# A change to a kernel

A Trainium2 kernel in raw Bass. Each change is traced through the code before it is run; then its result is given, and at the end why.

## The inputs

From the reference program:

~~~python
kernel_name = 'mk_xattn_ffn_d1_seqx_r8_4f8848'
~~~

The reference program's inputs, by name, type and shape:

~~~text
x: float32 [4, 256, 256]
ctx_1024: float32 [4, 256, 128]
L0_xattn_in_proj_w: float32 [256, 128]
L0_xattn_conv_w: float32 [256, 4]
L0_xattn_conv_b: float32 [256]
L0_xattn_x_proj_w: float32 [40, 256]
L0_xattn_dt_proj_w: float32 [256, 8]
L0_xattn_dt_proj_b: float32 [256]
L0_xattn_A_log: float32 [256, 16]
L0_xattn_D: float32 [256]
L0_ffn_sw1: float32 [2, 256, 176]
L0_ffn_sb1: float32 [2, 176]
L0_ffn_sw2: float32 [2, 176, 256]
L0_ffn_sb2: float32 [2, 256]
L0_ffn_rw1: float32 [32, 256, 176]
L0_ffn_rb1: float32 [32, 176]
L0_ffn_rw2: float32 [32, 176, 256]
L0_ffn_rb2: float32 [32, 256]
L0_ffn_router_w: float32 [256, 32]
L0_ffn_router_b: float32 [32]
~~~

## The kernel

This version passes the check below.

~~~python
from contextlib import ExitStack
import concourse.bass as bass
from concourse import mybir
F32 = mybir.dt.float32
F32R = mybir.dt.float32r
BF16 = mybir.dt.bfloat16
ALU = mybir.AluOpType
ACT = mybir.ActivationFunctionType
AX = mybir.AxisListType
P = 128
B, L, DX = 4, 256, 256
DC_IN = 128
KD = DX // P
NS, DR, KC = 16, 8, 4
NR, NSH, HID, TOPK = 32, 2, 176, 6
NT_S = -(-NSH * HID // P)
NT_R = NR * HID // P
NT = NT_S + NT_R
PAIRS = [[0, 1], [2]] + [[t, t + 1] for t in range(NT_S, NT, 2)]
NP = len(PAIRS)
NPR = NT_R // 2
NC = NS // 2
NBC = 3 * 2 * NS
NXA = NBC + DR
EPS = 1e-5
LOWEST = -3.0e38
HUGE = 3.0e38
WCH = 4
NW = -(-NT // WCH)
PAR = {}
_at = 0
for _name, _n in (("win", DX), ("cw", KD * KC), ("cb", KD), ("xall", KD * NXA), ("dtw", DX), ("dtb", KD),
                  ("alog", KD * NS), ("dd", KD), ("rw", KD * NR), ("rb", NR), ("b1", NT), ("ident", P)):
    PAR[_name] = (_at, _at + _n)
    _at += _n
NPAR = _at
NPAR_EARLY = PAR["cb"][1]
TURN_AT = 1
SKEW = 3
RING = 6
B2_AT = 4
UNITS = []
for _c in range(NC):
    UNITS += [(("B", _c), 2 * _c), (("C", _c), 2 * _c + 1)]
    for _k in range(KD):
        _u = 2 * _c + _k
        UNITS += [(("decay", _c, _k), max(_u - 1, 0)), (("bu", _c, _k), _u), (("scan", _c, _k), _u),
                  (("prod", _c, _k), _u), (("fold", _c, _k), _u)]
ZGATE = [("stats", 2), ("rs1", 3), ("nb1", 4), ("zz", 5), ("ez1", 6), ("ez2", 7), ("ez3", 8), ("zmul", 10)]
BACK = [("yfold", 16), ("x1", 17), ("mean", 18), ("centre", 19), ("var", 20), ("r2", 20), ("norm", 20), ("logits", 21),
        ("xh", 21), ("xl", 21), ("top", 21), ("ex", 22), ("gates", 22)]
THIS = UNITS + ZGATE + BACK
NEXT = [("xin", 14), ("cv0", 15), ("taps", 16), ("econv", 17), ("uclip", 17), ("usig", 18), ("u", 19), ("xall", 20),
        ("dtl", 21), ("split", 21), ("dt", 21), ("sp", 22), ("delta", 23)]
BEHIND = ("mean", "logits", "xall", "dt")
HEAD = [(n, 0) for n in ("xin", "cv0", "taps", "econv", "uclip", "usig", "u", "xall", "dtl", "dt", "split", "sp", "delta")]
for _c in range(NC):
    HEAD += [(("B", _c), 0)]
    HEAD += [(("decay", _c, _k), 0) for _k in range(KD)] + [(("bu", _c, _k), 0) for _k in range(KD)]
    HEAD += [(n, 0) for n in ((), ("stats",), ("rs1", "nb1"), ("zz",), ("ez1",), ("ez2",), ("ez3",), ("zmul",))[_c]]
    HEAD += [(("scan", _c, _k), 0) for _k in range(KD)]
    HEAD += [(("C", _c), 0)] + [(("prod", _c, _k), 0) for _k in range(KD)] + [(("piece", _c), 0)]
    HEAD += [(("sum", _c - 1), 0)] if _c else []
HEAD += [("rest", 0), ("xin", 1), ("cv0", 1), (("sum", NC - 1), 0), ("x1", 0), ("taps", 1), ("mean", 0), ("centre", 0),
         ("econv", 1), ("uclip", 1), ("usig", 1), ("var", 0), ("r2", 0), ("norm", 0), ("u", 1), ("xh", 0), ("logits", 0),
         ("xl", 0), ("top", 0), ("ex", 0), ("gates", 0)]
OPEN = [[("xall", 1), ("dtl", 1), ("split", 1)], [("dt", 1), ("sp", 1), ("delta", 1)],
        [(n, 1) for q in range(SKEW) for n, at in THIS if at == q]]
SPLIT = []
BIG = 2.0 ** 63
def xattn_ffn_kernel(nc: bass.Bass, xT_d, xr_d, ctx_d, par_d, small_d, w1_d, w2_d, selg_d, selbc_d, out_d):
    ctx = ExitStack()
    with ctx:
        def sb(name, shape, dt=F32):
            return ctx.enter_context(nc.sbuf_tensor(name, shape, dt))
        def ps(name, shape, dt=F32):
            return ctx.enter_context(nc.psum_tensor(name, shape, dt))
        def sem(name):
            return ctx.enter_context(nc.semaphore(name))
        xr = sb("xr", [P, B, KD, DX])
        ctxT = sb("ctxT", [P, B, L])
        par = sb("par", [P, NPAR])
        small = sb("small", [NR + NSH, DX])
        w1h = sb("w1h", [P, NT, KD * P], F32R)
        w1l = sb("w1l", [P, NT, KD * P], F32R)
        w2 = sb("w2", [P, RING, 2, DX])
        w2l = sb("w2l", [P, 4, 2, DX], F32R)
        w2h = sb("w2h", [P, 4, 2, DX], F32R)
        selg = sb("selg", [3 * NR, NT_R, P], BF16)
        selbc = sb("selbc", [3 * 2 * NS, 2 * NS], BF16)
        def pv(name):
            return par[:, PAR[name][0]:PAR[name][1]]
        win, cb, dtb, dd, rb, b1, ident = (pv(n) for n in ("win", "cb", "dtb", "dd", "rb", "b1", "ident"))
        xall = pv("xall").rearrange("p (k m) -> p k m", k=KD)
        cw = pv("cw").rearrange("p (k m) -> p k m", k=KD)
        rw = pv("rw").rearrange("p (k m) -> p k m", k=KD)
        dtw = pv("dtw")[NBC:NXA, :]
        b2x = small[:]
        identb = sb("identb", [P, P], BF16)
        meanw = sb("meanw", [P, P])
        aneg = sb("aneg", [P, KD * NS])
        epsc = sb("epsc", [P, 1])
        st6 = sb("st6", [P, KD, 6])
        mv = sb("mv", [P, KD, 2])
        rs1 = sb("rs1", [P, KD])
        nb1 = sb("nb1", [P, KD])
        cv = sb("cv", [P, KD, L])
        e1 = sb("e1", [P, KD, L])
        rec = sb("rec", [P, KD, L])
        u = sb("u", [P, KD, L])
        bcs = sb("bcs", [96, L], BF16)
        delta = sb("delta", [P, KD, L])
        du = sb("du", [P, KD, L])
        sz = sb("sz", [P, KD, L])
        dA = sb("dA", [P, KD, 2 * L])
        bu = sb("bu", [P, KD, 2 * L])
        pr = sb("pr", [P, KD, 2 * L])
        ya = sb("ya", [P, KD, 2 * L])
        x1 = sb("x1", [P, 2, KD, L])
        bcr, bcm, dtl = bu[0:96, 0, 0:L], bu[0:96, 1, 0:L // 2].bitcast(BF16), rec[NBC:NXA, 0, :]
        v, sp, ez = rec, e1, cv
        y = pr[:, :, 0:L]
        xc, xs, sq = ya[:, :, 0:L], ya[:, :, L:2 * L], y
        r2, n1, n2 = pr[:, 0, L:2 * L], pr[:, 1, L:2 * L], pr[:, 0, 0:L]
        xh = sb("xh", [P, 2, KD, L], F32R)
        xl = sb("xl", [P, 2, KD, L], F32R)
        lg = sb("lg", [P, 2, NR + 2])
        m8 = sb("m8", [P, 2, 8])
        nm = sb("nm", [P, 2])
        sink = sb("sink", [P, 1])
        rep = sb("rep", [P, 2, NR + 2])
        ex = sb("ex", [P, 2, NR])
        mask = sb("mask", [P, 2, NR])
        em = sb("em", [P, 2, NR])
        sm = sb("sm", [P, 2])
        rsm = sb("rsm", [P, 2])
        g34 = sb("g34", [P, 2, NR + NSH])
        gr = sb("gr", [P, 2, NR])
        g3 = sb("g3", [P, 2, 3, NR], BF16)
        gst = sb("gst", [3 * NR, L], BF16)
        gT = sb("gT", [NR + NSH, L])
        stage = sb("stage", [P, 2, WCH * KD * P])
        hg = stage[:].rearrange("p h (a b l) -> p (h a) b l", a=2, b=2)
        hh = sb("hh", [P, 4, 2, L], F32R)
        hl = sb("hl", [P, 4, 2, L], F32R)
        z = [ps(f"z{i}", [P, 2, L]) for i in range(2)]
        gb = [ps(f"gb{i}", [P, 2, L]) for i in range(2)]
        acc = ps("acc", [P, KD, L])
        bb = ps("bb", [P, 2, L])
        cc = ps("cc", [P, 2, L])
        misc = ps("misc", [P, 2, L])
        miscb = misc[:].rearrange("p a b -> p (a b)").bitcast(BF16)
        ld_early = sem("ld_early")
        ld_ctx, ld_par, ld_xr, ld_xT, ld_sel, ld_selg = (sem(n) for n in
                                                         ("ld_ctx", "ld_par", "ld_xr", "ld_xT", "ld_sel", "ld_selg"))
        ld_w1 = [sem(f"ld_w1_{i}") for i in range(2)]
        ld_w2 = [sem(f"ld_w2_{i}") for i in range(RING)]
        w1h_done, w1l_done = sem("w1h_done"), sem("w1l_done")
        dve_front_step, dve_z_step, dve_back_step, dve_router_step = (sem(n) for n in ("dve_front_step", "dve_z_step",
                                                                                        "dve_back_step",
                                                                                        "dve_router_step"))
        act_front_step, act_z_step = sem("act_front_step"), sem("act_z_step")
        aexp_done, aneg_done, const_done = sem("aexp_done"), sem("aneg_done"), sem("const_done")
        names = ["xin_done", "conv_done", "econv_done", "u_done", "xall_done", "dtl_done", "bcs_done", "dt_done",
                 "v_done", "sp_done", "delta_done", "zz_done", "ez_done", "zmul_done", "b_ready", "c_ready", "bu_done", "da_ready",
                 "scan_done", "prod_done", "y_folded", "x1_done", "xs_done", "mean_done", "sq_done", "var_done", "r2_done",
                 "xh_done", "xl_done", "logits_done", "nm_done", "ex_done", "g3_done", "turned", "gates_done",
                 "z_ready", "relu_done", "hg_done", "ot_done", "stored", "lnvar_done", "aggr_done", "rs1_done", "nb1_done",
                 "cv0_done", "y_added", "uclip_done", "usig_done", "gb_ready", "hh_done", "hl_done", "w2h_done", "w2l_done",
                 "l2_done"]
        S = {n: sem(n) for n in names}
        block = ctx.enter_context(nc.Block())
        def wait_w2(eng, b, p):
            eng.wait_ge(ld_w2[p % RING], b * (16 * NP // RING) + 16 * (p // RING + 1))
        class Steps:
            def __init__(self, eng, s, per):
                self.eng, self.s, self.n, self.per, self.base = eng, s, per, per, 0
            def start(self, b):
                assert self.n == self.per, self.n
                self.n, self.base = 0, b * self.per
            def did(self, ins):
                ins.then_inc(self.s, 1)
                self.n += 1
            def wait(self):
                self.eng.wait_ge(self.s, self.base + self.n)
            def then(self, ins):
                self.did(ins)
                self.wait()
        def run(eng, pair, step):
            def beside(b, p, this=True, later=True):
                return ([(n, b + 1) for n, at in THIS if this and at == p] +
                        [(n, b + 2) for n, at in NEXT if later and at == p])
            for name, b in HEAD:
                step(name, b)
            for p in range(SKEW):
                pair(0, p, OPEN[p])
            with eng.Fori(0, B - 2) as i:
                for p in range(SKEW, NP):
                    pair(i, p, beside(i, p))
                for p in range(SKEW):
                    pair(i + 1, p, beside(i + 1, p))
            for p in range(SKEW, NP):
                pair(B - 2, p, beside(B - 2, p, later=False))
            for p in range(SKEW):
                pair(B - 1, p, [])
            for p in range(SKEW, NP):
                pair(B - 1, p, [])
        def before(b, p, d):
            return (b, p - d) if p >= d else (b - 1, p - d + NP)
        def exists(b, p, d):
            return not (type(b) is int and b == 0 and p < d)
        def split(b, p):
            return p in SPLIT or (type(b) is int and b == B - 1)
        def nth_split(b, p):
            return b * len(SPLIT) + sum(split(b, q) for q in range(p + 1))
        def first(b):
            return type(b) is int and b == 0
        def products(b, c):
            return (pr, ya)[c % 2] if first(b) else (pr if c else ya)
        @block.sync
        def _(eng):
            eng.dma_start(par[:, 0:NPAR_EARLY], par_d[:, 0:NPAR_EARLY]).then_inc(ld_early, 16)
            eng.dma_start(ctxT[:, 0], ctx_d[:, 0]).then_inc(ld_early, 16)
            eng.dma_start(xr[:, 0], xr_d[:, 0]).then_inc(ld_xr, 16)
            eng.dma_start(par[:, NPAR_EARLY:], par_d[:, NPAR_EARLY:]).then_inc(ld_par, 16)
            eng.dma_start(small[:], small_d).then_inc(ld_par, 16)
            eng.dma_start(selbc[:], selbc_d).then_inc(ld_sel, 16)
            for b in range(2):
                eng.dma_start(x1[:, b], xT_d[:, :, b, :]).then_inc(ld_xT, 16)
            for i in range(NW):
                a, e = i * WCH, min(NT, (i + 1) * WCH)
                if i >= 2:
                    eng.wait_ge(w1l_done, i - 1)
                if i == 4:
                    eng.dma_start(ctxT[:, 1:], ctx_d[:, 1:]).then_inc(ld_ctx, 16)
                eng.dma_start(stage[:, i % 2, 0:(e - a) * KD * P].rearrange("p (t m) -> p t m", m=KD * P),
                              w1_d[:, a:e, :]).then_inc(ld_w1[i % 2], 16)
            eng.dma_start(selg[:], selg_d).then_inc(ld_selg, 16)
            def load_w2(p):
                t, n = PAIRS[p][0], len(PAIRS[p])
                eng.dma_start(w2[:, p % RING, 0:n, :], w2_d[:, t:t + n, :]).then_inc(ld_w2[p % RING], 16)
            for p in range(RING):
                load_w2(p)
            eng.dma_start(xr[:, 1:], xr_d[:, 1:]).then_inc(ld_xr, 16)
            def store(b):
                eng.wait_ge(S["ot_done"], b + 2)
                eng.dma_start(out_d[:, :, b, :], x1[:, b % 2]).then_inc(S["stored"], 16)
            def next_w2(b, p):
                eng.wait_ge(S["l2_done"], b * NP + p + 1)
                load_w2((p + RING) % NP)
            def next_x(b):
                eng.wait_ge(S["stored"], 16 * b + 16)
                eng.dma_start(x1[:, (b + 1) % 2], xT_d[:, :, b + 1, :]).then_inc(ld_xT, 16)
            for p in range(NP):
                next_w2(0, p)
            store(0)
            with eng.Fori(1, B - 1) as i:
                for p in range(NP):
                    if p == 2:
                        next_x(i)
                    next_w2(i, p)
                store(i)
            for p in range(NP - RING):
                next_w2(B - 1, p)
            store(B - 1)
            eng.wait_ge(S["stored"], 16 * (B + 1))
        def xin(b):
            return bb if type(b) is int and b < 2 else misc
        @block.tensor
        def _(pe):
            def sum_states(c):
                for k in range(KD):
                    for j in range(2):
                        if j == 0:
                            pe.wait_ge(S["prod_done"], c * KD + k + 1)
                        mm = pe.matmul(acc[:, k, :], ident, (pr, ya)[c % 2][:, k, j * L:(j + 1) * L],
                                       start=c + k + j == 0, stop=c == NC - 1 and j == 1, skip_group_check=True)
                mm.then_inc(S["y_added"], 1)
            def step(name, b):
                if name[0] == "B":
                    c = name[1]
                    if c:
                        pe.wait_ge(S["bu_done"], (b * NC + c) * KD)
                    else:
                        if first(b):
                            pe.wait_ge(ld_sel, 16)
                        pe.wait_ge(S["bcs_done"], b + 1)
                        pe.wait_ge(S["sp_done"], b + 1)
                    for j in range(2):
                        mm = pe.matmul(bb[:, j, :], selbc[:, 2 * c + j:2 * c + j + 1].broadcast_to([96, P]), bcs[:],
                                       start=True, stop=True)
                    mm.then_inc(S["b_ready"], 1)
                elif name[0] == "C":
                    c = name[1]
                    if c:
                        pe.wait_ge(S["prod_done"], (b * NC + c) * KD)
                    for j in range(2):
                        n = NS + 2 * c + j
                        mm = pe.matmul(cc[:, j, :], selbc[:, n:n + 1].broadcast_to([96, P]), bcs[:],
                                       start=True, stop=True)
                    mm.then_inc(S["c_ready"], 1)
                elif name[0] == "sum":
                    sum_states(name[1])
                elif name == "xin":
                    if first(b):
                        pe.wait_ge(ld_early, 32)
                    else:
                        pe.wait_ge(ld_ctx, 16)
                        pe.wait_ge(S["bu_done"], NC * KD)
                    for k in range(KD):
                        mm = pe.matmul(xin(b)[:, k, :], win[:, k * P:(k + 1) * P], ctxT[:, b, :], start=True, stop=True)
                    mm.then_inc(S["xin_done"], 1)
                elif name == "xall":
                    if first(b):
                        pe.wait_ge(ld_par, 32)
                    pe.wait_ge(S["u_done"], b + 1)
                    for k in range(KD):
                        mm = pe.matmul(cc[0:NXA, 0, :], xall[:, k, :], u[:, k, :], start=k == 0, stop=k == KD - 1)
                    mm.then_inc(S["xall_done"], 1)
                elif name == "dt":
                    pe.wait_ge(S["dtl_done"], b + 1)
                    for k in range(KD):
                        mm = pe.matmul(bb[:, k, :], dtw[:, k * P:(k + 1) * P], dtl, start=True, stop=True)
                    mm.then_inc(S["dt_done"], 1)
                elif name == "mean":
                    if first(b):
                        pe.wait_ge(const_done, 4)
                    pe.wait_ge(S["x1_done"], b + 1)
                    for k in range(KD):
                        mm = pe.matmul(misc[:, 0, :], meanw[:], x1[:, b % 2, k, :], start=k == 0, stop=k == KD - 1)
                    mm.then_inc(S["mean_done"], 1)
                elif name == "var":
                    pe.wait_ge(S["sq_done"], b + 1)
                    for k in range(KD):
                        mm = pe.matmul(misc[:, 0, :], meanw[:], sq[:, k, :], start=k == 0, stop=k == KD - 1)
                    mm.then_inc(S["var_done"], 1)
                elif name == "logits":
                    pe.wait_ge(S["xs_done"], b + 1)
                    for t in range(2):
                        for k in range(KD):
                            mm = pe.matmul(misc[:, t, 0:NR], xs[:, k, t * P:(t + 1) * P], rw[:, k, :],
                                           start=k == 0, stop=k == KD - 1)
                    mm.then_inc(S["logits_done"], 1)
            def turn(b):
                pe.wait_ge(S["g3_done"], b + 1)
                for t in range(2):
                    pe.transpose(miscb[0:3 * NR, t * P:(t + 1) * P], g3[:, t].rearrange("p a b -> p (a b)"), identb[:])
                for t in range(2):
                    mm = pe.transpose(misc[0:NR + NSH, 1, t * P:(t + 1) * P], g34[:, t, :], ident)
                mm.then_inc(S["turned"], 1)
            def second_layer(b, p):
                if split(b, p):
                    pe.wait_ge(S["hl_done"], nth_split(b, p))
                    pe.wait_ge(S["w2l_done"], nth_split(b, p))
                else:
                    pe.wait_ge(S["hg_done"], b * NP + p + 1)
                    wait_w2(pe, b, p)
                if p == 0:
                    pe.wait_ge(S["ot_done"], b + 1)
                for i, t in enumerate(PAIRS[p]):
                    for k in range(KD):
                        one = slice(k * P, (k + 1) * P)
                        parts = [(w2[:, p % RING, i, one], hg[:, p % 4, i, :])]
                        if split(b, p):
                            lo, hi = w2l[:, p % 4, i, one], w2h[:, p % 4, i, one]
                            parts = [(lo, hh[:, p % 4, i, :]), (hi, hl[:, p % 4, i, :]), (hi, hh[:, p % 4, i, :])]
                        for n, (weights, h) in enumerate(parts):
                            last = p == NP - 1 and i + 1 == len(PAIRS[p]) and n + 1 == len(parts)
                            mm = pe.matmul(acc[:, k, :], weights, h, start=t + k + n == 0, stop=last,
                                           skip_group_check=True)
                mm.then_inc(S["l2_done"], 1)
                if p == B2_AT:
                    for k in range(KD):
                        pe.matmul(acc[:, k, :], b2x[:, k * P:(k + 1) * P], gT[:], start=False, stop=False,
                                  skip_group_check=True)
            def pair(b, p, beside):
                if p == 0:
                    pe.wait_ge(S["xl_done"], b + 1)
                if exists(b, p, 2):
                    pe.wait_ge(S["hg_done"], b * NP + p - 1)
                for i, t in enumerate(PAIRS[p]):
                    if t % WCH == 0:
                        pe.wait_ge(w1l_done, t // WCH + 1)
                    for k in range(KD):
                        one = slice(k * P, (k + 1) * P)
                        xh_, xl_ = xh[:, b % 2, k, :], xl[:, b % 2, k, :]
                        pe.matmul(z[p % 2][:, i, :], w1l[:, t, one], xh_, start=k == 0, stop=False)
                        pe.matmul(z[p % 2][:, i, :], w1h[:, t, one], xl_, start=False, stop=False)
                        mm = pe.matmul(z[p % 2][:, i, :], w1h[:, t, one], xh_, start=False, stop=k == KD - 1)
                mm.then_inc(S["z_ready"], 1)
                if PAIRS[p][0] >= NT_S:
                    if PAIRS[p][0] == NT_S:
                        pe.wait_ge(ld_selg, 16)
                        pe.wait_ge(S["gates_done"], b + 1)
                    for i, t in enumerate(PAIRS[p]):
                        mm = pe.matmul(gb[p % 2][:, i, :], selg[:, t - NT_S, :], gst[:], start=True, stop=True)
                    mm.then_inc(S["gb_ready"], 1)
                if p == TURN_AT:
                    turn(b)
                for name, at in beside:
                    if name not in BEHIND:
                        step(name, at)
                if exists(b, p, SKEW):
                    second_layer(*before(b, p, SKEW))
                for name, at in beside:
                    if name in BEHIND:
                        step(name, at)
            run(pe, pair, step)
            for p in range(NP - SKEW, NP):
                second_layer(B - 1, p)
        @block.scalar
        def _(act):
            fr, zs = Steps(act, act_front_step, 3), Steps(act, act_z_step, 3)
            act.preload_act_table_set("natural_log_exp_and_others")
            todo = list(range(NW))
            def split_w1(n):
                for i in todo[:n]:
                    a, e = i * WCH, min(NT, (i + 1) * WCH)
                    act.wait_ge(ld_w1[i % 2], 16 * (i // 2 + 1))
                    act.activation(w1h[:, a:e, :].rearrange("p t m -> p (t m)"), stage[:, i % 2, 0:(e - a) * KD * P],
                                   ACT.Copy).then_inc(w1h_done, 1)
                del todo[:n]
            def step(name, b):
                if name == "cv0":
                    fr.start(b)
                    if first(b):
                        act.wait_ge(ld_early, 32)
                    else:
                        act.wait_ge(S["zmul_done"], b)
                    act.wait_ge(S["xin_done"], b + 1)
                    for k in range(KD):
                        ins = act.activation(cv[:, k, :], xin(b)[:, k, :], ACT.Identity, scale=cw[:, k, KC - 1:KC],
                                             bias=cb[:, k:k + 1])
                    ins.then_inc(S["cv0_done"], 1)
                elif name == "econv":
                    act.wait_ge(S["conv_done"], b + 1)
                    act.activation(e1[:], cv[:], ACT.Exp, scale=-1.0).then_inc(S["econv_done"], 1)
                elif name == "usig":
                    if first(b):
                        act.wait_ge(ld_par, 32)
                        act.activation(aneg[:], pv("alog"), ACT.Exp).then_inc(aexp_done, 1)
                    act.wait_ge(S["uclip_done"], b + 1)
                    fr.then(act.activation(e1[:], e1[:], ACT.Ln))
                    act.activation(e1[:], e1[:], ACT.Exp, scale=-1.0).then_inc(S["usig_done"], 1)
                    if first(b):
                        split_w1(1)
                elif name == "dtl":
                    act.wait_ge(S["xall_done"], b + 1)
                    act.activation(dtl, cc[NBC:NXA, 0, :], ACT.Copy).then_inc(S["dtl_done"], 1)
                    if first(b):
                        split_w1(1)
                elif name == "sp":
                    act.wait_ge(S["dt_done"], b + 1)
                    for k in range(KD):
                        ins = act.activation(sp[:, k, :], bb[:, k, :], ACT.Abs, bias=dtb[:, k:k + 1])
                    fr.then(ins)
                    fr.did(act.activation(sp[:], sp[:], ACT.Exp, scale=-1.0))
                    for k in range(KD):
                        act.activation(v[:, k, :], bb[:, k, :], ACT.Relu, bias=dtb[:, k:k + 1])
                    fr.wait()
                    act.activation(sp[:], sp[:], ACT.Ln, bias=1.0).then_inc(S["sp_done"], 1)
                elif name[0] == "decay":
                    c, k = name[1:]
                    if c:
                        act.wait_ge(S["scan_done"], (b * NC + c - 1) * KD + k + 1)
                    else:
                        act.wait_ge(S["delta_done"], b + 1)
                        if first(b):
                            act.wait_ge(aneg_done, 1)
                    for j in range(2):
                        n = k * NS + 2 * c + j
                        ins = act.activation(dA[:, k, j * L + 1:(j + 1) * L], delta[:, k, 1:L], ACT.Exp,
                                             scale=aneg[:, n:n + 1])
                    ins.then_inc(S["da_ready"], 1)
                elif name[0] == "piece":
                    split_w1(1)
                elif name == "rest":
                    split_w1(len(todo))
                elif name == "rs1":
                    zs.start(b)
                    act.wait_ge(S["aggr_done"], b + 1)
                    zs.then(act.activation(rs1[:], mv[:, :, 1], ACT.Ln, bias=epsc[:]))
                    act.activation(rs1[:], rs1[:], ACT.Exp, scale=-0.5).then_inc(S["rs1_done"], 1)
                elif name == "zz":
                    act.wait_ge(S["nb1_done"], b + 1)
                    for k in range(KD):
                        ins = act.activation(sz[:, k, :], xr[:, b, k, :], ACT.Identity, scale=rs1[:, k:k + 1],
                                             bias=nb1[:, k:k + 1])
                    ins.then_inc(S["zz_done"], 1)
                elif name == "ez1":
                    act.wait_ge(S["zz_done"], b + 1)
                    act.wait_ge(S["u_done"], b + 1)
                    zs.did(act.activation(ez[:], sz[:], ACT.Exp, scale=-1.0))
                elif name == "ez2":
                    zs.wait()
                    zs.did(act.activation(ez[:], ez[:], ACT.Ln, bias=1.0))
                elif name == "ez3":
                    zs.wait()
                    act.activation(ez[:], ez[:], ACT.Exp, scale=-1.0).then_inc(S["ez_done"], 1)
                elif name == "r2":
                    act.wait_ge(S["var_done"], b + 1)
                    act.activation(r2, misc[:, 0, :], ACT.Ln, bias=epsc[:]).then_inc(S["lnvar_done"], 1)
                    act.wait_ge(S["lnvar_done"], b + 1)
                    act.activation(r2, r2, ACT.Exp, scale=-0.5).then_inc(S["r2_done"], 1)
                elif name == "xh":
                    act.wait_ge(S["xs_done"], b + 1)
                    act.activation(xh[:, b % 2], xs, ACT.Copy).then_inc(S["xh_done"], 1)
                elif name == "ex":
                    act.wait_ge(S["nm_done"], b + 1)
                    for t in range(2):
                        ins = act.activation(ex[:, t, :], lg[:, t, 0:NR], ACT.Exp, bias=nm[:, t:t + 1])
                    ins.then_inc(S["ex_done"], 1)
            def pair(b, p, beside):
                if first(b) and p < SKEW:
                    act.wait_ge(w1l_done, NW)
                act.wait_ge(S["z_ready"], b * NP + p + 1)
                for i, t in enumerate(PAIRS[p]):
                    ins = act.activation(hg[:, p % 4, i, :], z[p % 2][:, i, :], ACT.Relu, bias=b1[:, t:t + 1])
                ins.then_inc(S["relu_done"], 1)
                if exists(b, p, 1) and split(*before(b, p, 1)):
                    upper_h(*before(b, p, 1))
                if split(b, p):
                    n = len(PAIRS[p])
                    wait_w2(act, b, p)
                    act.activation(w2h[:, p % 4, 0:n, :], w2[:, p % RING, 0:n, :], ACT.Copy).then_inc(S["w2h_done"], 1)
                if p == TURN_AT:
                    act.wait_ge(S["turned"], b + 1)
                    act.activation(gst[:], miscb[0:3 * NR, 0:L], ACT.Copy)
                    act.activation(gT[:], misc[0:NR + NSH, 1, :], ACT.Copy).then_inc(S["gates_done"], 1)
                for name, at in beside:
                    step(name, at)
            def upper_h(b, p):
                n = len(PAIRS[p])
                act.wait_ge(S["hg_done"], b * NP + p + 1)
                act.activation(hh[:, p % 4, 0:n], hg[:, p % 4, 0:n], ACT.Copy).then_inc(S["hh_done"], 1)
            run(act, pair, step)
            upper_h(B - 1, NP - 1)
        @block.vector
        def _(dve):
            fr, zs = Steps(dve, dve_front_step, 8), Steps(dve, dve_z_step, 2)
            bk, own = Steps(dve, dve_back_step, 8), Steps(dve, dve_router_step, 15)
            dve.memset(epsc[:], EPS).then_inc(const_done, 1)
            dve.memset(meanw[:], 1.0 / DX).then_inc(const_done, 1)
            dve.memset(dA[:].rearrange("p k (j l) -> p (k j) l", j=2)[:, :, 0:1], 0.0).then_inc(const_done, 1)
            dve.memset(lg[:], LOWEST).then_inc(S["ot_done"], 1)
            dve.memset(g34[:], 1.0 / NSH).then_inc(S["stored"], 16)
            def step(name, b):
                if name == "taps":
                    fr.start(b)
                    if first(b):
                        dve.wait_ge(ld_early, 32)
                    dve.wait_ge(S["xin_done"], b + 1)
                    dve.wait_ge(S["cv0_done"], b + 1)
                    for s in range(1, KC):
                        if s > 1:
                            fr.wait()
                        for k in range(KD):
                            ins = dve.scalar_tensor_tensor(cv[:, k, s:], xin(b)[:, k, 0:L - s],
                                                           cw[:, k, KC - 1 - s:KC - s], cv[:, k, s:],
                                                           ALU.mult, ALU.add)
                            if s < KC - 1:
                                fr.did(ins)
                    ins.then_inc(S["conv_done"], 1)
                elif name == "uclip":
                    dve.wait_ge(S["econv_done"], b + 1)
                    dve.tensor_scalar(e1[:], e1[:], BIG, 1.0, ALU.min, ALU.add).then_inc(S["uclip_done"], 1)
                elif name == "u":
                    if first(b):
                        dve.wait_ge(ld_par, 32)
                        dve.tensor_copy(identb[:], ident).then_inc(const_done, 1)
                        dve.wait_ge(aexp_done, 1)
                        dve.tensor_scalar(aneg[:], aneg[:], -1.0, None, ALU.mult).then_inc(aneg_done, 1)
                    dve.wait_ge(S["usig_done"], b + 1)
                    dve.tensor_tensor(u[:], cv[:], e1[:], ALU.mult).then_inc(S["u_done"], 1)
                elif name == "split":
                    dve.wait_ge(S["xall_done"], b + 1)
                    fr.then(dve.tensor_copy(bcs[:], cc[0:96, 0, :]))
                    fr.then(dve.tensor_tensor(bcr, cc[0:96, 0, :], bcs[:], ALU.subtract))
                    fr.then(dve.tensor_copy(bcm, bcr))
                    dve.tensor_copy(bcs[32:64, :], bcm[32:64, :])
                    dve.tensor_tensor(bcs[64:96, :], bcr[64:96, :], bcm[64:96, :],
                                      ALU.subtract).then_inc(S["bcs_done"], 1)
                elif name == "delta":
                    dve.wait_ge(S["sp_done"], b + 1)
                    fr.then(dve.tensor_tensor(delta[:], v[:], sp[:], ALU.add))
                    dve.tensor_tensor(du[:], delta[:], u[:], ALU.mult).then_inc(S["delta_done"], 1)
                elif name[0] == "bu":
                    c, k = name[1:]
                    if c == 0:
                        dve.wait_ge(S["delta_done"], b + 1)
                    else:
                        dve.wait_ge(S["prod_done"], (b * NC + c - 1) * KD + k + 1)
                    dve.wait_ge(S["b_ready"], b * NC + c + 1)
                    dve.tensor_tensor(bu[:, k, :].rearrange("p (j l) -> p j l", j=2), bb[:],
                                      du[:, k:k + 1, :].broadcast_to([P, 2, L]), ALU.mult).then_inc(S["bu_done"], 1)
                elif name[0] == "scan":
                    c, k = name[1:]
                    nth = (b * NC + c) * KD + k + 1
                    dve.wait_ge(S["bu_done"], nth)
                    dve.wait_ge(S["da_ready"], nth)
                    dve.tensor_tensor_scan(bu[:, k, :], dA[:, k, :], bu[:, k, :], 0.0, ALU.mult,
                                           ALU.add).then_inc(S["scan_done"], 1)
                elif name[0] == "prod":
                    c, k = name[1:]
                    dve.wait_ge(S["c_ready"], b * NC + c + 1)
                    if c > 1:
                        if first(b):
                            dve.wait_ge(S["y_added"], c - 1)
                        else:
                            dve.wait_ge(S["y_folded"], ((b - 1) * NC + c - 2) * KD + k + 1)
                    dve.wait_ge(S["scan_done"], (b * NC + c) * KD + k + 1)
                    dve.tensor_tensor(products(b, c)[:, k, :], bu[:, k, :], cc[:].rearrange("p a b -> p (a b)"),
                                      ALU.mult).then_inc(S["prod_done"], 1)
                elif name == "stats":
                    zs.start(b)
                    dve.wait_ge(ld_xr, 16 if first(b) else 32)
                    for k in range(KD):
                        zs.did(dve.bn_stats(st6[:, k, :], xr[:, b, k, :]))
                    zs.wait()
                    dve.memset(sink[:], 0.0)
                    for k in range(KD):
                        ins = dve.bn_aggr(mv[:, k, :], st6[:, k, :])
                    ins.then_inc(S["aggr_done"], 1)
                elif name == "nb1":
                    dve.wait_ge(S["rs1_done"], b + 1)
                    dve.scalar_tensor_tensor(nb1[:], mv[:, :, 0], -1.0, rs1[:], ALU.mult,
                                             ALU.mult).then_inc(S["nb1_done"], 1)
                elif name == "zmul":
                    dve.wait_ge(S["ez_done"], b + 1)
                    dve.tensor_tensor(sz[:], sz[:], ez[:], ALU.mult).then_inc(S["zmul_done"], 1)
                elif name == "x1":
                    bk.start(b)
                    if first(b):
                        dve.wait_ge(S["y_added"], NC)
                    else:
                        dve.wait_ge(S["y_folded"], b * NC * KD)
                    dve.wait_ge(ld_xT, b * 16 + 16)
                    ysum = acc if first(b) else y
                    for k in range(KD):
                        bk.did(dve.scalar_tensor_tensor(y[:, k, :], u[:, k, :], dd[:, k:k + 1], ysum[:, k, :], ALU.mult,
                                                        ALU.add))
                    bk.wait()
                    dve.wait_ge(S["zmul_done"], b + 1)
                    bk.then(dve.tensor_tensor(y, y, sz[:], ALU.mult))
                    dve.tensor_tensor(x1[:, b % 2], y, x1[:, b % 2], ALU.add).then_inc(S["x1_done"], 1)
                elif name == "centre":
                    dve.wait_ge(S["mean_done"], b + 1)
                    bk.then(dve.tensor_tensor(xc, x1[:, b % 2], misc[:, 0:1, :].broadcast_to([P, KD, L]), ALU.subtract))
                    dve.tensor_tensor(sq, xc, xc, ALU.mult).then_inc(S["sq_done"], 1)
                elif name == "norm":
                    dve.wait_ge(S["r2_done"], b + 1)
                    bk.then(dve.scalar_tensor_tensor(n1, misc[:, 0, :], EPS, r2, ALU.add, ALU.mult))
                    bk.then(dve.tensor_tensor(n2, n1, r2, ALU.mult))
                    bk.then(dve.tensor_scalar(n1, n2, -0.5, 1.5, ALU.mult, ALU.add))
                    bk.then(dve.tensor_tensor(n2, n1, r2, ALU.mult))
                    dve.tensor_tensor(xs, xc, n2.rearrange("p (o l) -> p o l", o=1).broadcast_to([P, KD, L]),
                                      ALU.mult).then_inc(S["xs_done"], 1)
                elif name == "xl":
                    dve.wait_ge(S["xh_done"], b + 1)
                    dve.tensor_tensor(xl[:, b % 2], xs, xh[:, b % 2].bitcast(F32), ALU.subtract).then_inc(S["xl_done"], 1)
                elif name == "top":
                    own.start(b)
                    dve.wait_ge(S["logits_done"], b + 1)
                    own.then(dve.tensor_tensor(lg[:, :, 0:NR], misc[:, :, 0:NR],
                                              rb.rearrange("p (o n) -> p o n", o=1).broadcast_to([P, 2, NR]), ALU.add))
                    dve.memset(sink[:], 0.0)
                    for t in range(2):
                        own.did(dve.max(m8[:, t, :], lg[:, t, 0:NR]))
                    own.wait()
                    dve.tensor_scalar(nm[:], m8[:, :, 0], -1.0, None, ALU.mult).then_inc(S["nm_done"], 1)
                elif name == "gates":
                    own.then(dve.memset(m8[:, :, TOPK:8], LOWEST))
                    dve.memset(sink[:], 0.0)
                    for t in range(2):
                        own.did(dve.match_replace(rep[:, t, :], m8[:, t, :], lg[:, t, :], HUGE))
                    own.wait()
                    own.then(dve.tensor_tensor(mask[:], rep[:, :, 0:NR], lg[:, :, 0:NR], ALU.not_equal))
                    dve.wait_ge(S["ex_done"], b + 1)
                    own.then(dve.tensor_tensor(em[:], ex[:], mask[:], ALU.mult))
                    own.then(dve.tensor_reduce(sm[:], em[:], AX.X, ALU.add))
                    own.then(dve.reciprocal(rsm[:], sm[:]))
                    for t in range(2):
                        own.did(dve.tensor_scalar(g34[:, t, 0:NR], em[:, t, :], rsm[:, t:t + 1], None, ALU.mult))
                    own.wait()
                    own.then(dve.tensor_copy(g3[:, :, 0, :], g34[:, :, 0:NR]))
                    own.then(dve.tensor_tensor(gr[:], g34[:, :, 0:NR], g3[:, :, 0, :], ALU.subtract))
                    own.then(dve.tensor_copy(g3[:, :, 1, :], gr[:]))
                    dve.tensor_tensor(g3[:, :, 2, :], gr[:], g3[:, :, 1, :], ALU.subtract).then_inc(S["g3_done"], 1)
            def pair(b, p, beside):
                dve.wait_ge(S["relu_done"], b * NP + p + 1)
                n = len(PAIRS[p])
                if PAIRS[p][0] >= NT_S:
                    dve.wait_ge(S["gb_ready"], b * NPR + p - (NP - NPR) + 1)
                    ins = dve.tensor_tensor(hg[:, p % 4], hg[:, p % 4], gb[p % 2][:], ALU.mult)
                else:
                    ins = dve.tensor_scalar(hg[:, p % 4, 0:n], hg[:, p % 4, 0:n], 1.0 / NSH, None, ALU.mult)
                ins.then_inc(S["hg_done"], 1)
                if exists(b, p, 1) and split(*before(b, p, 1)):
                    lower_h(*before(b, p, 1))
                if p == SKEW - 1 and exists(b, p, SKEW):
                    final(*before(b, p, SKEW)[:1])
                for name, at in beside:
                    step(name, at)
            def lower_h(b, p):
                n = len(PAIRS[p])
                dve.wait_ge(S["hh_done"], nth_split(b, p))
                dve.tensor_tensor(hl[:, p % 4, 0:n], hg[:, p % 4, 0:n], hh[:, p % 4, 0:n].bitcast(F32),
                                  ALU.subtract).then_inc(S["hl_done"], 1)
            def final(b):
                dve.wait_ge(S["l2_done"], b * NP + NP)
                dve.tensor_tensor(x1[:, b % 2], acc[:], x1[:, b % 2], ALU.add).then_inc(S["ot_done"], 1)
            run(dve, pair, step)
            lower_h(B - 1, NP - 1)
            final(B - 1)
        @block.gpsimd
        def _(pool):
            todo = list(range(NW))
            def split_w1(n):
                for i in todo[:n]:
                    a, e = i * WCH, min(NT, (i + 1) * WCH)
                    pool.wait_ge(w1h_done, i + 1)
                    pool.tensor_tensor(w1l[:, a:e, :].rearrange("p t m -> p (t m)"),
                                       stage[:, i % 2, 0:(e - a) * KD * P],
                                       w1h[:, a:e, :].rearrange("p t m -> p (t m)").bitcast(F32),
                                       ALU.subtract).then_inc(w1l_done, 1)
                del todo[:n]
            def step(name, b):
                if name[0] == "piece":
                    pool.wait_ge(S["scan_done"], (name[1] + 1) * KD)
                    split_w1(1)
                elif name[0] == "fold":
                    c, k = name[1:]
                    if c:
                        pool.wait_ge(S["prod_done"], (b * NC + c) * KD + k + 1)
                        if c > 1:
                            pool.wait_ge(S["y_folded"], ((b - 1) * NC + c - 2) * KD + k + 1)
                        pool.tensor_tensor(ya[:, k, :], ya[:, k, :], pr[:, k, :], ALU.add).then_inc(S["y_folded"], 1)
                elif name == "yfold":
                    for k in range(KD):
                        pool.wait_ge(S["y_folded"], ((b - 1) * NC + NC - 2) * KD + k + 1)
                        pool.tensor_tensor(y[:, k, :], ya[:, k, 0:L], ya[:, k, L:2 * L],
                                           ALU.add).then_inc(S["y_folded"], 1)
                elif first(b) and name in ("usig", "dtl"):
                    split_w1(1)
                elif name == "rest":
                    split_w1(len(todo))
            def pair(b, p, beside):
                for name, at in beside:
                    step(name, at)
                if split(b, p):
                    n = len(PAIRS[p])
                    pool.wait_ge(S["w2h_done"], nth_split(b, p))
                    pool.tensor_tensor(w2l[:, p % 4, 0:n, :], w2[:, p % RING, 0:n, :],
                                       w2h[:, p % 4, 0:n, :].bitcast(F32), ALU.subtract).then_inc(S["w2l_done"], 1)
            run(pool, pair, step)
def kernel(**inputs):
    import ml_dtypes
    import numpy as np
    import concourse.bacc as bacc
    from concourse.bass_utils import run_bass_kernel_spmd
    def get(n):
        return np.asarray(inputs[n])
    def halves(a):
        return a.reshape((KD, P) + a.shape[1:]).swapaxes(0, 1)
    x = get("x")
    xa = {k: get("L0_xattn_" + k) for k in ("in_proj_w", "conv_w", "conv_b", "x_proj_w", "dt_proj_w", "dt_proj_b",
                                            "A_log", "D")}
    ff = {k: get("L0_ffn_" + k) for k in ("sw1", "sb1", "sw2", "sb2", "rw1", "rb1", "rw2", "rb2", "router_w",
                                          "router_b")}
    f32 = x.dtype
    ns, off = NSH * HID, NT_S * P
    w1 = np.zeros((DX, NT * P), f32)
    w1[:, :ns] = ff["sw1"].transpose(1, 0, 2).reshape(DX, -1)
    w1[:, off:] = ff["rw1"].transpose(1, 0, 2).reshape(DX, -1)
    w2 = np.zeros((NT * P, DX), f32)
    w2[:ns] = ff["sw2"].reshape(-1, DX)
    w2[off:] = ff["rw2"].reshape(-1, DX)
    b1 = np.zeros((NT * P,), f32)
    b1[:ns] = ff["sb1"].reshape(-1)
    b1[off:] = ff["rb1"].reshape(-1)
    w1 = w1.reshape(KD, P, NT, P).transpose(1, 2, 0, 3).reshape(P, NT, KD * P)
    w2 = w2.reshape(NT, P, DX).transpose(1, 0, 2)
    xp = halves(xa["x_proj_w"].T)
    par = np.zeros((P, NPAR), f32)
    def put(name, a):
        par[:, PAR[name][0]:PAR[name][1]] = a.reshape(P, -1)
    put("win", xa["in_proj_w"].T)
    put("xall", np.concatenate([xp[:, :, DR:]] * 3 + [xp[:, :, :DR]], axis=2))
    par[NBC:NXA, PAR["dtw"][0]:PAR["dtw"][1]] = xa["dt_proj_w"].T
    put("cw", halves(xa["conv_w"]))
    put("cb", halves(xa["conv_b"]))
    put("dtb", halves(xa["dt_proj_b"]))
    put("alog", halves(xa["A_log"]))
    put("dd", halves(xa["D"]))
    put("rw", halves(ff["router_w"]))
    put("rb", np.broadcast_to(ff["router_b"], (P, NR)))
    put("b1", b1.reshape(NT, P).T)
    put("ident", np.eye(P, dtype=f32))
    small = np.zeros((NR + NSH, DX), f32)
    small[:NR] = ff["rb2"]
    small[NR:] = ff["sb2"]
    expert = np.arange(NR * HID) // HID
    selg = np.tile((expert[None, :] == np.arange(NR)[:, None]), (3, 1)).astype(ml_dtypes.bfloat16)
    selbc = np.tile(np.eye(2 * NS), (3, 1)).astype(ml_dtypes.bfloat16)
    arrays = {
        "in_xT": halves(x.transpose(2, 0, 1)),
        "in_xr": halves(x.transpose(1, 0, 2)).swapaxes(1, 2),
        "in_ctx": get("ctx_1024").transpose(2, 0, 1),
        "in_par": par,
        "in_small": small,
        "in_w1": w1,
        "in_w2": w2,
        "in_selg": selg.reshape(3 * NR, NT_R, P),
        "in_selbc": selbc,
    }
    arrays = {k: np.ascontiguousarray(a) for k, a in arrays.items()}
    nc = bacc.Bacc("TRN2", target_bir_lowering=False, num_devices=1, dynamic_dma_scratch_size=1024)
    args = [nc.dram_tensor(k, a.shape, mybir.dt.from_np(a.dtype), kind="ExternalInput").ap() for k, a in arrays.items()]
    out = nc.dram_tensor("out_0", (P, KD, B, L), F32, kind="ExternalOutput").ap()
    xattn_ffn_kernel(nc, *args, out)
    r = run_bass_kernel_spmd(nc, [arrays], core_ids=[0])
    o = r.results[0]["out_0"]
    return np.ascontiguousarray(o.transpose(2, 3, 1, 0).reshape(B, L, DX))
~~~

## The check

Each version is built for the chip and then run in the instruction-level simulator with its race detector on. The run must end, and the outputs must be finite and agree with the reference within bounds. A version can fail by a data race, a semaphore race, a deadlock, NaN or inf, wrong values, a read of memory that it has not written, or a refusal by the build. The simulator fills memory that was never written with NaN and refuses most reads of bytes that still belong to an earlier tile.

## Change 1, to the kernel above

~~~diff
--- before.py
+++ after.py
@@ -53,19 +53,25 @@
 NEXT = [("xin", 14), ("cv0", 15), ("taps", 16), ("econv", 17), ("uclip", 17), ("usig", 18), ("u", 19), ("xall", 20),
         ("dtl", 21), ("split", 21), ("dt", 21), ("sp", 22), ("delta", 23)]
 BEHIND = ("mean", "logits", "xall", "dt")
-HEAD = [(n, 0) for n in ("xin", "cv0", "taps", "econv", "uclip", "usig", "u", "xall", "dtl", "dt", "split", "sp", "delta")]
+HEAD = [(("warm", None, 11), 0), ("xin", 0), ("cv0", 0), ("taps", 0), (("warm", "conv_done", 6), 0), ("econv", 0), ("uclip", 0),
+        (("warm", "uclip_done", 6), 0), ("usig", 0), (("warm", "usig_done", 4), 0), ("u", 0), ("xall", 0), ("dtl", 0),
+        ("dt", 0), ("split", 0), ("sp", 0), ("delta", 0)]
 for _c in range(NC):
     HEAD += [(("B", _c), 0)]
     HEAD += [(("decay", _c, _k), 0) for _k in range(KD)] + [(("bu", _c, _k), 0) for _k in range(KD)]
-    HEAD += [(n, 0) for n in ((), ("stats",), ("rs1", "nb1"), ("zz",), ("ez1",), ("ez2",), ("ez3",), ("zmul",))[_c]]
+    HEAD += [(n, 0) for n in (("stats",), ("rs1", "nb1"), ("zz",), ("ez1",), ("ez2",), ("ez3",), ("zmul",), ())[_c]]
+    HEAD += [("xin", 1), ("cv0", 1)] if _c == NC - 1 else []
     HEAD += [(("scan", _c, _k), 0) for _k in range(KD)]
     HEAD += [(("C", _c), 0)] + [(("prod", _c, _k), 0) for _k in range(KD)] + [(("piece", _c), 0)]
     HEAD += [(("sum", _c - 1), 0)] if _c else []
-HEAD += [("rest", 0), ("xin", 1), ("cv0", 1), (("sum", NC - 1), 0), ("x1", 0), ("taps", 1), ("mean", 0), ("centre", 0),
-         ("econv", 1), ("uclip", 1), ("usig", 1), ("var", 0), ("r2", 0), ("norm", 0), ("u", 1), ("xh", 0), ("logits", 0),
-         ("xl", 0), ("top", 0), ("ex", 0), ("gates", 0)]
-OPEN = [[("xall", 1), ("dtl", 1), ("split", 1)], [("dt", 1), ("sp", 1), ("delta", 1)],
-        [(n, 1) for q in range(SKEW) for n, at in THIS if at == q]]
+HEAD += [("taps", 1), ("econv", 1), (("sum", NC - 1), 0), (("warm", None, 14), 0), ("x1", 0), (("warm", "conv_done", 14), 1),
+         ("mean", 0), (("warm", None, 8), 0), ("uclip", 1), ("usig", 1), ("rest", 0), ("centre", 0), ("u", 1), ("var", 0),
+         ("r2", 0), ("xall", 1), (("warm", None, 4), 0), ("dtl", 1), ("norm", 0), ("dt", 1), (("warm", None, 6), 0),
+         ("xh", 0), ("logits", 0), ("xl", 0), ("sp", 1), ("split", 1), ("top", 0), ("ex", 0), ("delta", 1)]
+OPEN = [[("gates", 0)],
+        [(n, 1) for n in (("B", 0), ("C", 0), ("decay", 0, 0), ("decay", 0, 1), ("bu", 0, 0), ("scan", 0, 0), ("prod", 0, 0))],
+        [(n, 1) for n in (("decay", 1, 0), ("bu", 0, 1), ("scan", 0, 1), ("prod", 0, 1), ("B", 1), ("bu", 1, 0),
+                          ("decay", 1, 1), ("scan", 1, 0), ("prod", 1, 0), ("fold", 1, 0), "stats")]]
 SPLIT = []
 BIG = 2.0 ** 63
 def xattn_ffn_kernel(nc: bass.Bass, xT_d, xr_d, ctx_d, par_d, small_d, w1_d, w2_d, selg_d, selbc_d, out_d):
@@ -97,6 +103,7 @@
         dtw = pv("dtw")[NBC:NXA, :]
         b2x = small[:]
         identb = sb("identb", [P, P], BF16)
+        ones = sb("ones", [P, L], BF16)
         meanw = sb("meanw", [P, P])
         aneg = sb("aneg", [P, KD * NS])
         epsc = sb("epsc", [P, 1])
@@ -167,7 +174,7 @@
                  "xh_done", "xl_done", "logits_done", "nm_done", "ex_done", "g3_done", "turned", "gates_done",
                  "z_ready", "relu_done", "hg_done", "ot_done", "stored", "lnvar_done", "aggr_done", "rs1_done", "nb1_done",
                  "cv0_done", "y_added", "uclip_done", "usig_done", "gb_ready", "hh_done", "hl_done", "w2h_done", "w2l_done",
-                 "l2_done"]
+                 "l2_done", "ones_done"]
         S = {n: sem(n) for n in names}
         block = ctx.enter_context(nc.Block())
         def wait_w2(eng, b, p):
@@ -301,6 +308,12 @@
                     mm.then_inc(S["c_ready"], 1)
                 elif name[0] == "sum":
                     sum_states(name[1])
+                elif name[0] == "warm":
+                    pe.wait_ge(S["ones_done"], 1)
+                    if name[1]:
+                        pe.wait_ge(S[name[1]], b + 1)
+                    for _ in range(name[2]):
+                        pe.matmul(z[0][:, 0, :], ones[:, 0:P], ones[:], start=True, stop=True)
                 elif name == "xin":
                     if first(b):
                         pe.wait_ge(ld_early, 32)
@@ -459,6 +472,8 @@
                         act.activation(v[:, k, :], bb[:, k, :], ACT.Relu, bias=dtb[:, k:k + 1])
                     fr.wait()
                     act.activation(sp[:], sp[:], ACT.Ln, bias=1.0).then_inc(S["sp_done"], 1)
+                    if first(b):
+                        split_w1(1)
                 elif name[0] == "decay":
                     c, k = name[1:]
                     if c:
@@ -539,6 +554,7 @@
         def _(dve):
             fr, zs = Steps(dve, dve_front_step, 8), Steps(dve, dve_z_step, 2)
             bk, own = Steps(dve, dve_back_step, 8), Steps(dve, dve_router_step, 15)
+            dve.memset(ones[:], 1.0).then_inc(S["ones_done"], 1)
             dve.memset(epsc[:], EPS).then_inc(const_done, 1)
             dve.memset(meanw[:], 1.0 / DX).then_inc(const_done, 1)
             dve.memset(dA[:].rearrange("p k (j l) -> p (k j) l", j=2)[:, :, 0:1], 0.0).then_inc(const_done, 1)
@@ -740,7 +756,7 @@
                         pool.wait_ge(S["y_folded"], ((b - 1) * NC + NC - 2) * KD + k + 1)
                         pool.tensor_tensor(y[:, k, :], ya[:, k, 0:L], ya[:, k, L:2 * L],
                                            ALU.add).then_inc(S["y_folded"], 1)
-                elif first(b) and name in ("usig", "dtl"):
+                elif first(b) and name in ("usig", "dtl", "sp"):
                     split_w1(1)
                 elif name == "rest":
                     split_w1(len(todo))
~~~

### Trace

1. The diff, hunk by hunk.
   - HEAD, first part: `warm` steps are added for batch 0. The gate steps (`stats` to `zmul`) move one chunk earlier. `("xin", 1)` and `("cv0", 1)` move into chunk 7.
   - HEAD tail and OPEN: batch 1's `xall`, `dtl`, `dt`, `sp`, `split`, `delta` move into HEAD. `gates` of batch 0 moves to pair 0. Batch 1's first units go to pairs 1 and 2.
   - New SBUF tile `ones` [128, 256] BF16 and semaphore `ones_done`.
   - New `warm` branch on PE, writing `z[0][:, 0, :]`.
   - ACT `sp` and Pool `sp` each gain one weight-split piece for batch 0.
   - DVE gains `memset(ones)` as its first instruction.

2. Does `ones` fit? Bytes per partition:
   - xr 8192, ctxT 4096, par 1037*4 = 4148, small 1024, w1h and w1l 96256, w2 12288, w2l and w2h 16384, selg and selbc 11328.
   - Small constants 980, seven 2048-byte tiles plus bcs 14848, dA/bu/pr/ya 16384, x1 4096, xh and xl 8192, router tiles 3852, stage 8192, hh and hl 16384.
   - Total 226644, and 227156 with `ones`. The Trainium skill's SBUF page gives 224 KiB active, 229376 bytes; less the 1024 scratch asked for is 228352. About 1.2 KiB remains, and rounding small tiles to 32 bytes costs under 300. It fits on this reckoning.

3. `pe.matmul(z[0][:, 0, :], ones[:, 0:P], ones[:], start=True, stop=True)`: K=128, M=128, N=256 fp32, half a bank. Both operands are BF16 SBUF, and PE waits `ones_done` >= 1 from the memset. Does any other engine touch `z[0]` then? Only the ACT relu in `pair` reads z, after `z_ready`. All warms sit in HEAD, ahead of pair 0 on PE, and pair 0 restarts the bank with `start=k == 0`. The Trainium skill's TensorE page says matmuls complete in program order, so the scratch sums are overwritten.

4. Can a warm wait hang? Batch 0: `conv_done` >= 1, `uclip_done` >= 1 and `usig_done` >= 1 depend, of PE's own work, only on xin(0), already issued by PE. Batch 1: `conv_done` >= 2 needs taps(1), which precedes x1 on DVE and needs xin(1) and cv0(1), both earlier. On the other engines `("warm", ...)` matches no branch; Pool's `name in (...)` compares a tuple with strings. No cycle.

5. Split counts: NT = 47, NW = 12. ACT and Pool each do usig, dtl, sp (3), eight pieces, then rest (1): 12. The ACT sp piece, i=2, waits `ld_w1[0]` >= 32; its DMA waits `w1l_done` >= 1, from Pool's usig piece. In chunk c, i=3+c needs a DMA gated on `w1l_done` >= 2+c, while Pool reaches 3+c once scans through c-1 are done. At c=7, 9 are needed and 10 are available. The last, i=11, needs 10. Stage slots stay guarded, and hg (aliasing stage) still waits `w1l_done` >= NW.

6. Is xin(1) safe in chunk 7? PE order is B7, xin(1), C7, sum6. It overwrites bb after `wait_ge(S["bu_done"], NC * KD)` = 16, which DVE reaches from b_ready 8 and chunk 6's products before needing C7. `ld_ctx` comes from the DMA gated on `w1l_done` >= 3, met by the three early pieces. cv0(1) overwrites cv (also ez) after `zmul_done` >= 1; zmul now sits in chunk 6 on DVE. ACT `fr` has counted 1+2 = 3, so the assertion holds.

7. Earlier gate: stats in chunk 0 waits `ld_xr` >= 16. Could the second xr DMA supply it? That DMA follows `w1l_done` >= 10, hence Pool pieces and scans issued after stats; no. rs1 waits aggr_done, nb1 waits rs1_done, zz waits nb1_done, ez1 waits zz and u, zmul waits ez_done. ACT's waits in each chunk look to DVE steps already reachable.

8. The new tail by queue. PE: sum7, mean, var, xall(1), dt(1), logits. DVE: taps(1), x1, uclip, centre, u(1), norm, xl, split(1), top, delta(1). ACT: econv, usig, rest, r2, dtl(1), xh, sp(1), ex. The chain x1, mean, centre, var, r2, norm never needs a later step. u(1) precedes norm, so xall(1) runs; dtl(1) follows r2, and dt(1) follows it. xh gets xs from norm; sp(1) gets dt_done; ex gets nm from top. No circular wait appears.

9. Overwrites in that tail.
   - u(1) follows x1's read of u on DVE.
   - xall(1) writes cc after u_done 2, behind prod7. dtl reads cc partitions 96–103 while split reads 0–95: different quadrants, allowed by the Trainium skill's PSUM page.
   - dt(1) writes bb after dtl_done 2, behind the cv0(1) read and, through u_done, the taps read.
   - sp(1) writes e1 after u's read, and rec after dt_done, so PE has finished with dtl.
   - split(1) rewrites bcs after xall_done 2, issued behind C7 on PE.
   - delta(1) follows sp_done 2, issued behind the decays that read delta.

10. Is every early unit of batch 1 in OPEN? THIS at 0..2 holds B0, C0, B1; decay 00, 01, 10, 11; bu, scan and prod 00, 01, 10; folds and stats. Only fold(0, k) is missing, and it does nothing for `c` = 0.

11. Pair 0: DVE gates(0) gives own 3+12 = 15; turn in pair 1 waits g3_done 1. Pair 1: B0 waits bcs_done 2 and sp_done 2, then C0 overwrites cc after both its readers. prod00 overwrites ya (xs) after relu_done 2, hence after xh, with logits already awaited by top.
    Pair 2: B1 waits bu_done 18, reached by bu01. scan10 waits da_ready 19, and decay10 is the 19th. prod10 waits c_ready 10, but C1 is at pair 3: does PE get there? Pair 3 waits hg_done 2 only, then C1 waits prod_done 18, already given by prod01. The wait ends. fold10 waits prod_done 19.

12. The loop from pair 3 finds the counters unchanged: fr 8, bk 8, zs 2, own 15 on DVE, and y_folded 14+2 per later batch. Nothing remaining is out of order.

13. No fault was found. The riskiest new access is xin(1) overwriting bb in chunk 7, closed by `pe.wait_ge(S["bu_done"], NC * KD)`. The slim SBUF margin is the remaining doubt. The forecast is a pass.

Verdict before the run: it passes the check (chance of passing: 89 in 100).

### Result

The version passed the check. It also gave the right result on a Trainium2 chip.

## Why change 1 passed

A near version deadlocked:

~~~text
DeadlockException: Deadlock detected!
simulate(): machine quiescent with 35 timeline(s) still parked — deadlock:
  core 0 I-1062: parked on SemWait { wait: SyncWait { sync_type: semaphore, id: 163, ant_name: Some("hg_done"), wait_mode: sem_ge_reg, wait_value: None, wait_reg: Some("PE_tmp_1059") }, receive_overhead_ns: 29 }
  core 0 I-122: parked on SemWait { wait: SyncWait { sync_type: semaphore, id: 179, ant_name: Some("l2_done"), wait_mode: sem_ge_imm, wait_value: Some(16), wait_reg: None }, receive_overhead_ns: 0 }
  core 0 I-2936: parked on SemWait { wait: SyncWait { sync_type: semaphore, id: 127, ant_name: Some("conv_done"), wait_mode: sem_ge_reg,
~~~

From that version to this one:

~~~diff
--- before.py
+++ after.py
@@ -72,5 +72,5 @@
         [(n, 1) for n in (("B", 0), ("C", 0), ("decay", 0, 0), ("decay", 0, 1), ("bu", 0, 0), ("scan", 0, 0), ("prod", 0, 0))],
         [(n, 1) for n in (("decay", 1, 0), ("bu", 0, 1), ("scan", 0, 1), ("prod", 0, 1), ("B", 1), ("bu", 1, 0),
-                          ("scan", 1, 0), ("prod", 1, 0), ("fold", 1, 0), "stats")]]
+                          ("decay", 1, 1), ("scan", 1, 0), ("prod", 1, 0), ("fold", 1, 0), "stats")]]
 SPLIT = []
 BIG = 2.0 ** 63
~~~

The fragile place is the hand-written `OPEN`, which replaced a list built from `THIS`. `("decay", c, k)` and `("scan", c, k)` pair only by count: each decay adds one to `da_ready`, and the scan waits `nth = (b * NC + c) * KD + k + 1`. The loop resumes at pair 3, so `OPEN` must hold all batch 1 units of pairs 0 to 2, `("decay", 1, 1)` included; only the empty `("fold", 0, k)` units are absent.

The near version lacked that entry. Batch 1 then adds 15, not 16. `("scan", 1, 1)` needs 20, which `("decay", 2, 0)` supplies wrongly, and the shift runs on until `("scan", 7, 1)` in pair 15 needs 32 and finds 31. The next decay needs `delta_done` 3, which the stuck vector queue produces later.

The message fits: `l2_done` waits for 16, since the tensor queue finishes second layer 14 in pair 17 and parks on `hg_done`, likely for 17 in pair 18; `conv_done` waits for taps from pair 16. The vector wait itself is not in the printed part, so the parked scan is likely. The rule comes from the code. Simulator and chip both passed this version.

The trace in hindsight. Step 10 decided it: it listed the units of `THIS` at 0 to 2, "decay 00, 01, 10, 11", and found only `("fold", 0, k)` missing. Step 11 counted the matching waits, with "decay10 is the 19th" and `prod10` met by C1 in pair 3. Recounted: 227156 bytes, NW = 12, `own` 15 and `fr` 8 agree. Step 13 named `xin(1)` over `bb` as riskiest; the near version's fault lay in the list of step 10. The allowance in step 2 for rounding small tiles was a guess; the result settles that the tiles fit.

To carry over. When a schedule list is hand-written in place of a generated one and waits are computed counts, check that each unit the generator gave still appears exactly once for each engine; one missing increment can be masked by the next and stall far later.
